# A change to a kernel

A Trainium2 kernel in raw Bass. Each change is traced through the code before it is run; then its result is given, and at the end why.

## The inputs

From the reference program:

~~~python
kernel_name = 'mk_adaln_d2_jaxref_r8_3ce3ea'
~~~

The reference program's inputs, by name, type and shape:

~~~text
L0_attn_x: float32 [16, 256, 128]
L0_attn_Wq: float32 [128, 128]
L0_attn_bq: float32 [128]
L0_attn_Wk: float32 [128, 128]
L0_attn_bk: float32 [128]
L0_attn_Wv: float32 [128, 128]
L0_attn_bv: float32 [128]
L0_attn_Wpos: float32 [128, 128]
L0_attn_Wout: float32 [128, 128]
L0_attn_bout: float32 [128]
L0_attn_u_bias: float32 [16, 8]
L0_attn_v_bias: float32 [16, 8]
L0_attn_ln_gamma: float32 [128]
L0_attn_ln_beta: float32 [128]
L0_ffn_router_w: float32 [8, 128]
L0_ffn_w_gate: float32 [8, 256, 128]
L0_ffn_w_up: float32 [8, 256, 128]
L0_ffn_w_down: float32 [8, 128, 256]
L0_c: float32 [16, 128]
L0_wmod: float32 [128, 768]
L1_attn_wq: float32 [128, 128]
L1_attn_bq: float32 [128]
L1_attn_wk: float32 [128, 128]
L1_attn_bk: float32 [128]
L1_attn_wv: float32 [128, 128]
L1_attn_bv: float32 [128]
L1_attn_wo: float32 [128, 128]
L1_attn_bo: float32 [128]
L1_ffn_w_gate: float32 [352, 128]
L1_ffn_w_up: float32 [352, 128]
L1_ffn_w_down: float32 [128, 352]
L1_c: float32 [16, 128]
L1_wmod: float32 [128, 768]
~~~

## The kernel

This version passes the check below. Parts that the changes do not touch are left out, as marked.

~~~python
from contextlib import ExitStack
import numpy as np
import concourse.bass as bass
from concourse import mybir
F32 = mybir.dt.float32
F16 = mybir.dt.float16
I32 = mybir.dt.int32
ALU = mybir.AluOpType
ACT = mybir.ActivationFunctionType
AX_X = mybir.AxisListType.X
B, T, D = 16, 256, 128
H, DH = 16, 8
N = B * T
NT = N // 128
PAIRS = NT // 2
IL = 128 // B
HID, E = 256, 8
FF = 352
NPOS = 2 * T - 1
ND = D + H
SCALE = float(DH) ** -0.5
C_POS, C_BD, C_ID, C_TOT = 0, 512, 640, 768
# ... lines 23 to 38 left out
class Chain:
    def __init__(self, eng, sem):
        self.eng, self.sem, self.n, self.base = eng, sem, 0, 0
    def __call__(self, ins):
        self.n += 1
        ins.then_inc(self.sem, 1)
        self.eng.wait_ge(self.sem, self.base + self.n)
def adaln_program(nc, a, out):
    consts = nc.inline_tensor(shape_constants(), name="shape_constants").ap()
# ... lines 48 to 52 left out
    pos_d = nc.dram_tensor("positions_split", [H, 3, DH, 512], F16, kind="Internal").ap()
# ... lines 54 to 58 left out
    def sem(name):
        return outer.enter_context(nc.semaphore(name))
    with outer:
        R1 = sb("R1", [128, N], F32, outer)
        R2 = sb("R2", [128, NT, D], F32, outer)
        CON = sb("CON", [128, C_TOT], F32, outer)
        MOD = [sb(f"MOD{l}", [128, 6, D], F32, outer) for l in range(2)]
# ... lines 66 to 68 left out
        LN = sb("LN", [128, 6, NT], F32, outer)
        PS = outer.enter_context(nc.psum_tensor("PS", [128, 8, 512], F32))
        XX = sb("XX", [128, 4 * N], F16, outer)
        YY = sb("YY", [128, 4 * N], F16, outer)
        RN = sb("RN", [E, 128], F32, outer)
        RT2 = sb("RT2", [128, 2, E], F16, outer)
        banks = [PS[:, i, :] for i in range(8)]
        XP, XC = ([XX[:, (2 * i + j) * N:(2 * i + j + 1) * N] for j in range(2)] for i in range(2))
        YP, YC = ([YY[:, (2 * i + j) * N:(2 * i + j + 1) * N] for j in range(2)] for i in range(2))
        WGN, WUN, WDN = (YY[:, N * i:N * i + N].bitcast(F32).rearrange("p (k d) -> p k d", k=16) for i in range(3))
# ... lines 79 to 87 left out
        COL = sb("COL", [128, 8], F32, at)
        CTR = sb("CTR", [128, 2, 128], F32, at)
        BVR = sb("BVR", [128, 128], F32, at)
        BOUT = sb("BOUT", [128, 128], F32, at)
        WQT, WKT, WPT, WVT, WOT = (sb(n, [128, 128], F32, at) for n in ("WQT", "WKT", "WPT", "WVT", "WOT"))
# ... lines 93 to 96 left out
        TM = [sb(f"TM{j}", [128, 288], F16, at) for j in range(2)]
# ... lines 98 to 102 left out
        P = [REG[:, 4096 * j:4096 * j + 4096] for j in range(2)]
# ... lines 104 to 109 left out
        WMOD = [P[1][:, 512 + 6 * D * l:512 + 6 * D * (l + 1)] for l in range(2)]
        WN = P[1][:, 512 + 12 * D:512 + 17 * D].rearrange("p (w d) -> p w d", w=5)
        HN = P[0].rearrange("p (n d) -> p n d", n=NT)
# ... lines 113 to 135 left out
        VN = sb("VN", [128, B, 2, 130], F32, l1)
        EX = [sb(f"EX{j}", [128, 512], F32, l1) for j in range(2)]
        RL = [sb(f"RL{j}", [128, 512], F32, l1) for j in range(2)]
        KVM = sb("KVM", [128, B, ND], F32, l1)
# ... lines 140 to 143 left out
        HN3 = sb("HN3", [128, NT, D], F32, ff)
        XQ = sb("XQ", [128, NT, D], F32, ff)
        QS = [t.bitcast(F32) for t in (XX[:, 0:2 * N], XX[:, 2 * N:4 * N])]
        AM = [sb(f"AM{j}", [128, NT * 8], F32, ff) for j in range(3)]
# ... lines 148 to 152 left out
        XT = [sb(f"XT{j}", [128, 2, 128], F32, ff) for j in range(2)]
        HT = sb("HT", [128, 2, 3, 128], F32, ff)
        YB = [sb(f"YB{j}", [128, 2, 128], F32, ff) for j in range(2)]
        pair_buffers = [[QS[j][:, 2 * FF * v:2 * FF * (v + 1)].rearrange("p (k s) -> p k s", s=16) for j in range(2)]
# ... lines 157 to 163 stand in the diff
        loop_per = [0]
        pre_ready, gap_ready, l_kkm, f_xt, f_q = (sem(s) for s in ("pre_ready", "gap_ready", "l_kkm", "f_xt", "f_q"))
        pe_prep, prep_done = sem("pe_prep"), sem("prep_done")
        h_ready, t_done, t_evac = sem("h_ready"), sem("t_done"), sem("t_evac")
        var_ready, rstd_ready = sem("var_ready"), sem("rstd_ready")
        proj, high_done, stage, v_mm, v_done = (sem(s) for s in ("proj", "high_done", "stage", "v_mm", "v_done"))
        zeroed = sem("zeroed")
        x_in = [sem(f"x_in{p}") for p in range(2)]
        y_in = [sem(f"y_in{p}") for p in range(2)]
        max_mm, max_done, neg_ready = (sem(s) for s in ("max_mm", "max_done", "neg_ready"))
        neg_in = [sem(f"neg_in{i}") for i in range(2)]
        st_mm, exp_done, pv_mm, ev_done = (sem(s) for s in ("st_mm", "exp_done", "pv_mm", "ev_done"))
        den_out, den_in, rec_ready, rec_out, rec_in, norm_done, num_out = (sem(s) for s in (
            "den_out", "den_in", "rec_ready", "rec_out", "rec_in", "norm_done", "num_out"))
        t_den_out, t_den_in, t_rec_out, t_rec_in, t_norm, t_num_out = (sem(s) for s in (
            "t_den_out", "t_den_in", "t_rec_out", "t_rec_in", "t_norm", "t_num_out"))
        o_in, o_mm, o_add = sem("o_in"), sem("o_mm"), sem("o_add")
        ld_moe, ld_l1, ld_ff = (sem(s) for s in ("ld_moe", "ld_l1", "ld_ff"))
        m_tr, m_ev, lg_mm, cmb = sem("m_tr"), sem("m_ev"), sem("lg_mm"), sem("cmb")
        gu_mm, sg_done, h_done, y_mm, acc_done = (sem(s) for s in ("gu_mm", "sg_done", "h_done", "y_mm", "acc_done"))
        l_q, l_ex, l_qd, l_kv, l_kvd, l_kk, l_kkd = (sem(s) for s in (
            "l_q", "l_ex", "l_qd", "l_kv", "l_kvd", "l_kk", "l_kkd"))
        l_nd, l_ndd, l_o, l_od = (sem(s) for s in ("l_nd", "l_ndd", "l_o", "l_od"))
        f_w, f_tr, f_ev, f_gu, f_sg, f_h, f_ht, f_hv, f_y, f_out = (sem(s) for s in (
            "f_w", "f_tr", "f_ev", "f_gu", "f_sg", "f_h", "f_ht", "f_hv", "f_y", "f_out"))
        f_ye, f_yg, x_round = sem("f_ye"), sem("f_yg"), sem("x_round")
        stored = sem("stored")
        block = outer.enter_context(nc.Block())
# ... lines 192 to 198 stand in the diff
        def key_row(b):
# ... lines 200 to 218 stand in the diff
                p = h % 2
                src = pos_d[h]
                window = bass.AP(src.tensor, src.offset, [[64, 4], [512, 3 * DH], [1, 319]])
                sp.dma_start(TB[p][0:96, 0:319], window).then_inc(x_in[p], 16)
            def maximum_positions(h):
                p = h % 2
                src = pos_d[h, 0]
                window = bass.AP(src.tensor, src.offset, [[32, 8], [512, DH], [1, 287]])
                sp.dma_start(TM[p][0:64, 0:287], window).then_inc(y_in[p], 16)
# ... lines 228 to 230 left out
            def maximum_keys(h):
                sp.dma_start(KM[h % 2][:, :], khi_d[DH * h:DH * h + DH, :].rearrange("d (n j) -> n d j", n=B))\
                    .then_inc(y_in[h % 2], 16)
            def maximum_queries(h, src):
                for s in range(8):
                    sp.dma_start(YP[h % 2][8 * (7 - s):8 * (7 - s) + 8, :].rearrange("p (b s a) -> p s b a", b=B, s=8)[:, s],
                                 src.rearrange("p (b s a) -> p s b a", b=B, s=8)[:, s]).then_inc(y_in[h % 2], 16)
            def first_position_queries(h):
                p, rows = h % 2, slice(DH * h, DH * h + DH)
                for j in range(4):
                    cols = slice(1024 * (3 - j), 1024 * (3 - j) + 1024)
                    for k, part in enumerate(PARTS):
                        to = 24 * j + 8 * k
                        sp.dma_start(XP[p][to:to + 8, cols], NAT[NAT_QV + part][rows, cols]).then_inc(x_in[p], 16)
            def first_content_queries(h):
                p, rows = h % 2, slice(DH * h, DH * h + DH)
                for w in range(4):
                    for k, part in enumerate(PARTS):
                        to = 24 * w + 8 * k
                        sp.dma_start(XC[p][to:to + 8, :].rearrange("p (c w i) -> p w c i", c=4, w=4)[:, w],
                                     NAT[NAT_QU + part][rows, :].rearrange("p (c w i) -> p w c i", c=4, w=4)[:, w]).then_inc(x_in[p], 16)
            def score_queries(h):
                p = h % 2
                both, high = qv_d[h].rearrange("k d x -> (k d) x"), qv_d[h, 0]
                for j in range(4):
                    cols = slice(1024 * (3 - j), 1024 * (3 - j) + 1024)
                    sp.dma_start(XP[p][24 * j:24 * j + 16, cols], both[:, cols]).then_inc(x_in[p], 16)
                    sp.dma_start(XP[p][24 * j + 16:24 * j + 24, cols], high[:, cols]).then_inc(x_in[p], 16)
                both, high = (t.rearrange("p (c w i) -> p w c i", c=4, w=4)
                              for t in (qu_d[h].rearrange("k d x -> (k d) x"), qu_d[h, 0]))
                xc = XC[p][:, :].rearrange("p (c w i) -> p w c i", c=4, w=4)
                for w in range(4):
                    sp.dma_start(xc[24 * w:24 * w + 16, w], both[:, w]).then_inc(x_in[p], 16)
                    sp.dma_start(xc[24 * w + 16:24 * w + 24, w], high[:, w]).then_inc(x_in[p], 16)
            sp.wait_ge(prep_done, 4)
# ... lines 266 to 278 stand in the diff
                                 NAT[NAT_K + part][DH * h:DH * h + DH, :].rearrange("p (w x) -> p w x", w=4)).then_inc(k_first, 16)
            sp.wait_ge(khi_first, 16)
            for h in range(2):
                maximum_keys(h)
            sp.wait_ge(high_done, 16)
            maximum_queries(0, NQB[0:DH, :])
            sp.wait_ge(stage, 16)
# ... lines 286 to 288 left out
            sp.wait_ge(stage, 24)
# ... lines 290 to 342 left out
            sp.wait_ge(zeroed, 14)
            for k, w in enumerate(("gate", "up")):
                src = a["L1_ffn_w_" + w]
                at0 = 384 * k
                sp.dma_start(FN[:, at0:at0 + 256].rearrange("p (c d) -> p c d", c=2),
                             src[0:256, :].rearrange("(c p) d -> p c d", p=128)).then_inc(ld_ff, 16)
                sp.dma_start(FN[0:96, at0 + 256:at0 + 384], src[256:FF, :]).then_inc(ld_ff, 16)
            sp.dma_start(FN[:, 768:768 + FF], a["L1_ffn_w_down"]).then_inc(ld_ff, 16)
            with sp.Fori(0, NT // 4) as c:
                sp.wait_ge(f_out, 2 * c + 2)
                for l in range(IL):
                    sp.dma_start(out_tok[l][:, bass.ds(4 * c, 4), :],
                                 R2[B * l:B * (l + 1), bass.ds(4 * c, 4), :]).then_inc(stored, 16)
# ... lines 356 to 380 stand in the diff
                gp.tensor_tensor(bias, bias, gate, ALU.mult).then_inc(bias_done, 1)
                gp.wait_ge(bias_done, done)
                for c in range(8):
                    t = x[:, 4 * c:4 * c + 4, :]
                    last = gp.tensor_tensor(t, t, bias.unsqueeze(1).to_broadcast([128, 4, D]), ALU.add)
                last.then_inc(bias_done, 1)
                gp.wait_ge(bias_done, done + 1)
            def residual(products, x, tmp, done):
                for c in range(8):
# ... lines 390 to 406 stand in the diff
            gp.wait_ge(stage, 24)
            for part in range(2):
                gp.dma_start(qv_d[1:H, part], NAT[NAT_QV + part][DH:128, :]).then_inc(qv_out, 16)
# ... lines 410 to 415 stand in the diff
                gp.wait_ge(den_out, 16 * (h + 1))
                gp.dma_start(RC[h % 2][:, :], den_d[h % 2].rearrange("(p x) -> p x", p=128)).then_inc(den_in, 16)
            def normalise(h):
                p = h % 2
# ... lines 420 to 426 left out
                gp.tensor_tensor(EV[p], EV[p], RB[p], ALU.mult).then_inc(norm_done, 1)
                gp.wait_ge(norm_done, h + 1)
                for g in range(4):
                    gp.dma_start(R1[DH * h:DH * h + DH, :].rearrange("p (c g x) -> p c g x", c=4, g=4)[:, :, g],
# ... lines 431 to 434 left out
            residual(o_mul, R2, TMP, o_add)
# ... lines 436 to 447 left out
            gp.memset(FN[:, :], 0.0).then_inc(zeroed, 1)
# ... lines 449 to 451 left out
            for c in range(4):
                k = slice(BLOCKS * c, BLOCKS * (c + 1))
                gp.wait_ge(x_round, c + 1)
                gp.tensor_tensor(XQ[:, :, :].rearrange("p n (k s) -> p (n k) s", s=16)[:, k],
                                 QS[0][:, :].rearrange("p (k s) -> p k s", s=16)[:, k],
                                 AM[2][:, k].unsqueeze(2).to_broadcast([128, BLOCKS, 16]), ALU.mult).then_inc(h_ready, 2)
            def output(m, v):
# ... lines 459 to 462 left out
                x = R2[:, bass.ds(2 * m, 2), :]
                gp.tensor_tensor(x, x, YB[v][:, :, :], ALU.add).then_inc(f_out, 1)
            def scale_hidden(m, v):
                gp.wait_ge(f_round, m + 1)
                q = HQ[v][:, :, :].rearrange("p u (k s) -> p (u k) s", s=16)
                gp.tensor_tensor(q, pair_buffers[v][0],
                                 pair_buffers[v][4].unsqueeze(2).to_broadcast([128, 2 * FF // 16, 16]), ALU.mult).then_inc(f_q, 1)
            gp.sem_inc(f_q, 1)
# ... lines 471 to 478 left out
        @block.scalar
        def _(act):
            A = nc.scalar.activation
# ... lines 482 to 503 stand in the diff
                    A(NQB[:, :].rearrange("p (b i) -> p b i", b=B)[:, :, 32 * chunk:32 * chunk + 32],
# ... lines 505 to 510 stand in the diff
                act.dma_start(row[:, half], NEG[half][:, :]).then_inc(neg_in[half], 16)
            def content_rows(h, src, batches):
# ... lines 513 to 519 stand in the diff
            shift_row(0, 0)
            shift_row(0, 1)
            for h in range(H):
                for u in range(8):
# ... lines 524 to 532 left out
                    A(P[jt][:, 1024 * up:1024 * up + 1024].rearrange("p (k x) -> p k x", k=2), ST[u % 2], ACT.Exp).then_inc(exp_done, 1)
# ... lines 534 to 543 left out
            for c in range(12):
# ... lines 545 to 547 left out
                A(W2[w][:, 0, k4, :], t, ACT.Copy, scale=WS).then_inc(m_ev, 1)
            act.wait_ge(m_tr, 13)
            A(RT2[:, 0, :], banks[4][:, 0:E], ACT.Copy, scale=WS).then_inc(m_ev, 1)
            act.wait_ge(num_out, 64 * (H - 1))
            act.wait_ge(t_num_out, 64)
            for c in range(8):
                if c >= 2:
                    act.wait_ge(o_mm, c - 1)
                A(OB[c % 2].rearrange("p (q a b) -> p q a b", q=4, a=8), NUM[:, c % 2::2, c // 2], ACT.Copy).then_inc(o_in, 1)
            centre(3, R2, HN1, centred)
            for c in range(8):
                act.wait_ge(t_done, 8 + c + 1)
                cols = slice(512 * c, 512 * c + 512)
                A(XH[:, 0, cols], banks[4 + c % 2][:, :], ACT.Copy)
                A(R1[:, cols], banks[4 + c % 2][:, :], ACT.Copy).then_inc(t_evac, 1)
            act.wait_ge(gap_ready, 1)
            A(M1[2][:, :, :], M1[2][:, :, :], ACT.Exp).then_inc(cmb, 1)
            def high_hidden(tc, k):
                act.wait_ge(hb_done, 16 * tc + k + 3)
                act.wait_ge(y_mm, 8 * tc + k // 2 + 1)
                A(HH[k % 4][:, 0, :], HB[k % 2][:, :], ACT.Copy).then_inc(hi_done, 1)
            with act.Fori(0, 8) as tc:
                for k in range(16):
                    act.wait_ge(gu_mm, 16 * tc + k + 1)
                    act.wait_ge(hb_done, 16 * tc + k + 1)
                    A(SG[k % 2][:, :], banks[k % 2][:, :], ACT.Silu, scale=1.0 / WS).then_inc(sg_done, 1)
# ... lines 574 to 577 left out
            for c in range(8):
                act.wait_ge(t_done, 16 + c + 1)
                A(R1[:, 512 * c:512 * c + 512], banks[4 + c % 2][:, :], ACT.Copy).then_inc(t_evac, 1)
            act.wait_ge(ld_l1, 128)
            for c in range(8):
# ... lines 583 to 585 left out
                A(EX[c % 2][:, :], banks[c % 2][:, :], ACT.Exp, bias=BQ1[:, 0:1]).then_inc(l_ex, 1)
            for c in range(16):
# ... lines 588 to 591 left out
                A(EX[c % 2][:, 0:256].rearrange("p (j d) -> p j d", j=2), KN[:, c, :, :], ACT.Exp).then_inc(l_ex, 1)
            for c in range(8):
                act.wait_ge(l_tr, c + 1)
                A(R1_bi[:, 2 * c:2 * c + 2, :], banks[6 + c % 2].rearrange("p (b i) -> p b i", b=2), ACT.Copy).then_inc(l_ev, 1)
            centre(5, R2, HN3, centred)
            def evacuate_x(chunks):
                for c in chunks:
                    act.wait_ge(t_done, 24 + c + 1)
                    A(R1[:, 512 * c:512 * c + 512], banks[4 + c % 2][:, :], ACT.Copy).then_inc(t_evac, 1)
            evacuate_x(range(6))
            def stationary(m, v):
                A(XT[v][:, :, :], R1[:, bass.ds(256 * m, 256)].rearrange("p (u t) -> p u t", u=2), ACT.Copy).then_inc(f_xt, 1)
            def evacuate_output(m, v):
# ... lines 605 to 607 left out
                A(YB[v][:, :, :], PS[:, 6:8, 0:128], ACT.Copy).then_inc(f_ye, 1)
            def silu_gate(m):
                act.wait_ge(f_gu, m + 1)
                A(SGP[:, :, :], gate_up[:, :, 0], ACT.Silu).then_inc(f_sg, 1)
            def evacuate_hidden(m):
# ... lines 613 to 616 left out
                A(HT[0:96, :, 2, :], t[0:96, :, 2], ACT.Copy).then_inc(f_hv, 1)
            act.sem_inc(f_hv, 1)
            act.sem_inc(f_ye, 1)
            act.wait_ge(t_evac, 30)
# ... lines 621 to 624 left out
            act.wait_ge(t_evac, 32)
# ... lines 626 to 644 left out
                if m + 3 < PAIRS:
                    stationary(m + 3, (m + 1) % 2)
                evacuate_output(m, m % 2)
        @block.tensor
# ... lines 649 to 669 stand in the diff
                    if c >= 2:
                        pe.wait_ge(t_evac, 8 * k + c - 1)
# ... lines 672 to 680 stand in the diff
                mm(bank, (WKT, WQT, WQT)[kind][:, :],
# ... lines 682 to 687 stand in the diff
                    pe.wait_ge(v_done, c - 1)
                for j in range(4):
                    b, jt = 2 * c + j // 2, j % 2
                    last = mm(banks[6 + c % 2][:, 128 * j:128 * j + 128],
                              R1_bi[:, b, 128 * jt:128 * jt + 128], WVT[:, :], start=True, stop=True)
                last.then_inc(v_mm, 1)
            pe.wait_ge(stage, 24)
            pe.wait_ge(v_done, 8)
            def maximum_scores(h, kk):
# ... lines 697 to 701 left out
                yp = YP[p][:, :].rearrange("p (m a) -> p a m", a=32)
                yc = YC[p][:, :].rearrange("p (m a) -> p a m", a=32)
                for half in range(2):
                    a = 2 * kk + half
                    o = banks[4 + kk % 2][:, T * half:T * half + T]
                    mm(o, yp[:, a], TM[p][:, 31 - a:31 - a + T], start=True, stop=False)
# ... lines 708 to 762 left out
            for c in range(12):
                if c >= 2:
                    pe.wait_ge(w_low, c - 1)
                src = (WGN, WUN, WDN)[c // 4]
# ... lines 767 to 780 left out
            pe.wait_ge(t_evac, 16)
# ... lines 782 to 808 left out
            pe.sem_inc(y_mm, 2)
# ... lines 810 to 823 left out
            pe.wait_ge(t_evac, 24)
            pe.wait_ge(ld_l1, 128)
            for c in range(8):
                if c >= 2:
                    pe.wait_ge(l_qd, c - 1)
                mm(banks[c % 2], L1W[:, 0, :], R1[:, 512 * c:512 * c + 512], start=True, stop=True).then_inc(l_q, 1)
# ... lines 830 to 889 left out
            pe.sem_inc(f_y, 1)
            pe.sem_inc(f_ht, 1)
# ... lines 892 to 899 left out
            def hidden_and_down(m, v):
# ... lines 901 to 909 left out
                for u in range(2):
                    for c in range(3):
                        k = (128, 128, 96)[c]
                        last = mm(banks[6 + u][:, 0:128], HT[0:k, u, c, :], WD1[0:k, c, :], start=(c == 0), stop=(c == 2))
# ... lines 914 to 916 left out
            pe.wait_ge(t_evac, 32)
# ... lines 918 to 923 left out
            hidden_and_down(PAIRS - 1, 1)
        @block.vector
        def _(ve):
            TT, TS, STT = nc.vector.tensor_tensor, nc.vector.tensor_scalar, nc.vector.scalar_tensor_tensor
# ... lines 928 to 935 stand in the diff
                me, mo = STAT[:, tiles, 1], STAT[:, tiles, 4]
                mean, var, t = LN[:, 0, tiles], LN[:, 1, tiles], LN[:, 4, tiles]
                TT(t, me, mo, ALU.subtract)
                TT(mean, me, mo, ALU.add)
                step(TT(var, STAT[:, tiles, 2], STAT[:, tiles, 5], ALU.add))
                TS(mean, mean, -0.5, None, ALU.mult)
                step(TT(t, t, t, ALU.mult))
                step(TS(t, t, 0.25, 1e-5, ALU.mult, ALU.add))
                STT(var, var, 1.0 / D, t, ALU.mult, ALU.add).then_inc(var_ready, 1)
            def scaled(order, dst, scale):
                for c in range(8):
# ... lines 947 to 990 stand in the diff
            for c in range(24):
                kind, chunk, bank = projection(c)
                cols = slice(512 * chunk, 512 * chunk + 512)
# ... lines 994 to 999 stand in the diff
                TT(VB[:, 2 * c:2 * c + 2, :, :, 0:DH], banks[6 + c % 2].rearrange("p (b j h e) -> p b j h e", b=2, j=2, e=DH),
                   BVR[:, :].rearrange("p (h e) -> p h e", e=DH).unsqueeze(1).unsqueeze(1).to_broadcast([128, 2, 2, H, DH]),
                   ALU.add).then_inc(v_done, 1)
# ... lines 1003 to 1007 left out
            def negate(h, half):
                ve.wait_ge(max_done, 16 * h + 8 * half + 8)
                if h:
                    ve.wait_ge(neg_in[half], 16 * h)
                TS(NEG[half][:, :], MX[h % 2][:, 16 * half:16 * half + 16], -1.0, None, ALU.mult).then_inc(neg_ready, 1)
# ... lines 1013 to 1040 left out
            def weights_low(chunks):
                for c in chunks:
# ... lines 1043 to 1045 left out
                    STT(W2[w][:, 1, k4, :], t, WS, W2[w][:, 0, k4, :], ALU.mult, ALU.subtract).then_inc(w_low, 1)
# ... lines 1047 to 1053 left out
            TT(EV[p_end], EV[p_end], RB[p_end], ALU.mult).then_inc(t_norm, 1)
            weights_low(range(8, 12))
            ve.wait_ge(m_ev, 13)
            STT(RT2[:, 1, :], banks[4][:, 0:E], WS, RT2[:, 0, :], ALU.mult, ALU.subtract).then_inc(w_low, 1)
            def gate_projection(c, bank, gate, tmp, product, added):
                if c >= 2:
                    ve.wait_ge(added, c - 1)
                TT(tmp.rearrange("p (n d) -> p n d", n=4), bank.rearrange("p (n d) -> p n d", n=4),
                   gate.unsqueeze(1).to_broadcast([128, 4, D]), ALU.mult).then_inc(product, 1)
            for c in range(8):
                ve.wait_ge(o_mm, c + 1)
# ... lines 1065 to 1071 stand in the diff
                ve.wait_ge(t_evac, 8 + c + 1)
                cols = slice(512 * c, 512 * c + 512)
                TT(XH[:, 1, cols], R1[:, cols], XH[:, 0, cols], ALU.subtract).then_inc(x_high, 1)
            ve.wait_ge(pool, E)
            ve.wait_ge(lg_mm, 1)
            lg = banks[6].rearrange("p (n s e) -> p s n e", s=2, e=E)
            step(TS(LG[0][:, :, :], lg[:, 0], 1.0 / WS, None, ALU.mult))
            step(STT(LG[0][:, :, :], lg[:, 1], 1.0 / WS, LG[0][:, :, :], ALU.mult, ALU.add))
            def best(src, onehot, top, rank):
                step(nc.vector.tensor_reduce(top[:, :, 0], src[:, :, :], AX_X, ALU.max))
                step(TT(onehot[:, :, :], src[:, :, :], top[:, :, :].to_broadcast(wide), ALU.is_ge))
                step(TT(LG[2][:, :, :], onehot[:, :, :], RANK[:, :, :], ALU.mult))
                step(nc.vector.tensor_reduce(rank[:, :, 0], LG[2][:, :, :], AX_X, ALU.max))
                step(TT(onehot[:, :, :], LG[2][:, :, :], rank[:, :, :].to_broadcast(wide), ALU.is_equal))
            best(LG[0], LG[1], M1[0], M1[1])
            step(STT(LG[0][:, :, :], LG[1][:, :, :], -3.0e38, LG[0][:, :, :], ALU.mult, ALU.add))
            best(LG[0], LG[3], M1[2], M1[3])
            TT(M1[2][:, :, :], M1[2][:, :, :], M1[0][:, :, :], ALU.subtract).then_inc(gap_ready, 1)
            ve.wait_ge(cmb, 1)
            step(TS(M1[4][:, :, :], M1[2][:, :, :], 1.0, None, ALU.add))
# ... lines 1092 to 1107 left out
            def hidden_product(tc, k):
# ... lines 1109 to 1111 left out
                STT(HB[k % 2][:, :], banks[2 + k % 2], 1.0 / WS, SG[k % 2][:, :], ALU.mult, ALU.mult).then_inc(hb_done, 1)
            def low_hidden(tc, k):
                ve.wait_ge(hi_done, 16 * tc + k + 1)
                TT(HH[k % 4][:, 1, :], HB[k % 2][:, :], HH[k % 4][:, 0, :], ALU.subtract).then_inc(h_done, 1)
            def finish(tc):
                weigh(tc, E - 1)
                ve.wait_ge(acc_done, 8 * tc + 10)
                TT(ACC2[:, :, :], ACC[:, :, :], MOD[0][:, 5, :].unsqueeze(1).to_broadcast([128, 4, D]), ALU.mult).then_inc(cmbt, 1)
                ve.wait_ge(cmbt, 3 * tc + 2)
                x4 = R2[:, bass.ds(4 * tc, 4), :]
                TT(x4, x4, ACC2[:, :, :], ALU.add).then_inc(cmbt, 1)
            def chunk(tc, first):
# ... lines 1124 to 1139 left out
            chunk(0, True)
            with ve.Fori(1, 8) as tc:
                chunk(tc, False)
            weigh(7, E - 2)
# ... lines 1144 to 1150 stand in the diff
                STT(dst, e, 1.0, r, ALU.min, ALU.add).then_inc(done, 1)
            for c in range(8):
                ve.wait_ge(l_ex, c + 1)
                step(TS(RL[c % 2][:, :], banks[c % 2], BQ1[:, 0:1], 0.0, ALU.add, ALU.max))
                feature_map(QT[:, 512 * c:512 * c + 512], EX[c % 2][:, :], RL[c % 2][:, :], l_qd)
            def keys_values(b):
                ve.wait_ge(l_kv, b + 1)
                kv = banks[2 + b % 2].rearrange("p (j s d) -> p j s d", j=2, s=2)
                for s, dst in enumerate((KN[:, b, :, :], VN[:, b, :, 0:128])):
                    TT(dst, kv[:, :, s, :], BKV[:, 128 * s:128 * s + 128].unsqueeze(1).to_broadcast([128, 2, 128]),
                       ALU.add).then_inc(l_kvd, 1)
            def key_features(b):
                r = RL[b % 2][:, 0:256].rearrange("p (j d) -> p j d", j=2)
                ve.wait_ge(l_kvd, 2 * b + 2)
                step(TS(r, KN[:, b, :, :], 0.0, None, ALU.max))
# ... lines 1166 to 1169 left out
            for b in range(B):
# ... lines 1171 to 1173 left out
            for b in range(B):
                ve.wait_ge(l_kkm, b + 1)
                TT(KVM[:, b, 0:D], banks[4 + b % 2][:, 0:128], blockdiag, ALU.mult).then_inc(l_kkd, 1)
                TS(KVM[:, b, D:], blockdiag[:, 0:D:DH], banks[4 + b % 2][:, 128:129], None, ALU.mult).then_inc(l_kkd, 1)
            for c in range(8):
# ... lines 1179 to 1185 left out
                step(TS(z, nd[:, :, :, D:], 1e-6, None, ALU.add))
                step(nc.vector.reciprocal(z, z))
                TT(CT[c % 2][:, :].rearrange("p (b j h e) -> p b j h e", b=2, j=2, e=DH),
                   nd[:, :, :, 0:D].rearrange("p b j (h e) -> p b j h e", e=DH),
                   z.unsqueeze(4).to_broadcast([128, 2, 2, H, DH]), ALU.mult).then_inc(l_ndd, 1)
            for c in range(8):
                ve.wait_ge(l_o, c + 1)
                gate_projection(c, banks[4 + c % 2], MOD[1][:, 2, :], CT[c % 2][:, :], l_mul, l_od)
            def quantise(x, m, s, am, step=step):
                shape = list(x.shape)
                inv, scale = (v.unsqueeze(len(shape) - 1).to_broadcast(shape) for v in am[1:3])
                step(nc.vector.tensor_reduce(am[0], x, AX_X, ALU.max, apply_absolute_value=True))
                step(TS(am[2], am[0], float(np.float32(1.0) / np.float32(6.0)), 1e-12, ALU.mult, ALU.max))
                step(nc.vector.reciprocal(am[1], am[2]))
                step(STT(m, x, 2.0 ** -23 - 1.0, inv, ALU.mult, ALU.mult))
                step(TS(s.bitcast(I32), m.bitcast(I32), 0x40800000, 0x0B400000, ALU.bitwise_and, ALU.bitwise_or))
                step(STT(m, s, 1.5 * 2 ** 22, m, ALU.max, ALU.add))
# ... lines 1203 to 1209 stand in the diff
                t = [QS[j][:, 0:16 * nb].rearrange("p (k s) -> p k s", s=16) for j in range(2)]
                rounded, scale = quantise(w, t[0], t[1], [AM[j][:, 0:nb] for j in range(3)])
                step(rounded)
                step(TT(w, t[0], scale, ALU.mult))
            ve.sem_inc(f_w, 1)
# ... lines 1215 to 1217 left out
            nc.vector.tensor_copy(WD1[:, 0:2, :], banks[2][:, 0:256].rearrange("p (c d) -> p c d", c=2)).then_inc(f_ev, 1)
            nc.vector.tensor_copy(WD1[0:96, 2, :], banks[2][0:96, 256:384]).then_inc(f_ev, 1)
            scaled(3, HN3, MOD[1][:, 4, :])
            w = HN3[:, :, :].rearrange("p n (k s) -> p (n k) s", s=16)
# ... lines 1222 to 1228 stand in the diff
            loop_step = Chain(ve, loop_dve)
            steps_hidden, steps_pair = 6, 6
            def hidden(m, v, before):
                loop_step.n, loop_step.base = 0, before
# ... lines 1233 to 1236 left out
                TT(HQ[v][:, :, :], SGP[:, :, :], gate_up[:, :, 1], ALU.mult).then_inc(f_h, 1)
# ... lines 1238 to 1265 left out
~~~

## The check

Each version is built for the chip and then run in the instruction-level simulator with its race detector on. The run must end, and the outputs must be finite and agree with the reference within bounds. A version can fail by a data race, a semaphore race, a deadlock, NaN or inf, wrong values, a read of memory that it has not written, or a refusal by the build. The simulator fills memory that was never written with NaN and refuses most reads of bytes that still belong to an earlier tile.

## Change 1, to the kernel above

~~~diff
--- before.py
+++ after.py
@@ -157,7 +157,9 @@
                         + [AM[j][:, 2 * FF // 16 * v:2 * FF // 16 * (v + 1)] for j in range(3)] for v in range(2)]
         gate_up = PS[:, 0:4, 0:FF].rearrange("p (u w) f -> p u w f", w=2)
         ff.close()
-        ld_x, ld_con, ld_w, ld_c, ld_col = (sem(s) for s in ("ld_x", "ld_con", "ld_w", "ld_c", "ld_col"))
+        ld_con, ld_pos, ld_w, ld_col = (sem(s) for s in ("ld_con", "ld_pos", "ld_w", "ld_col"))
+        ld_x = [sem(f"ld_x{q}") for q in range(4)]
+        ld_c = [sem(f"ld_c{l}") for l in range(2)]
         dve, pool, act_s, pe_s = sem("dve_step"), sem("pool_step"), sem("act_step"), sem("pe_step")
         khi_first, k_first, khi_out, k_out, qvb_out, qv_out, qu_out, pos_out, ones_set, w_low, hb_done, hi_done, x_high, f_round, l_tr, l_ev, root_done, centred, scale_done, mod_ready, bias_done, o_mul, l_mul = (sem(s) for s in ("khi_first", "k_first", "khi_out", "k_out", "qvb_out", "qv_out", "qu_out", "pos_out", "ones_set", "w_low", "hb_done", "hi_done", "x_high", "f_round", "l_tr", "l_ev", "root_done", "centred", "scale_done", "mod_ready", "bias_done", "o_mul", "l_mul"))
         cmbt, loop_dve = sem("cmbt"), sem("loop_dve")
@@ -192,7 +194,11 @@
         x_tok = a["L0_attn_x"].rearrange("b (n l) d -> l b n d", l=IL)
         out_tok = out.rearrange("b (n l) d -> l b n d", l=IL)
         def projection(c):
-            return c // 8, c % 8, banks[(0, 1, 2, 3, 4, 5)[c % 6]]
+            kind, chunk = (1, c) if c < 4 else (0, c - 4) if c < 12 else (1, c - 8) if c < 16 else (2, c - 16)
+            return kind, chunk, banks[c % 6]
+        NORMS = ((1, 0), (1, 1), (1, 2), (2, 0), (1, 3), (2, 1), (2, 2), (2, 3))
+        def turn(norm, q):
+            return NORMS.index((norm, q)) + 1
         PARTS = (0, 1, 0)
         X_FIRST, X_LOADS = (16 * (12 + 12 + 2), 16 * (8 + 8 + 2)), 16 * (8 + 8 + 2)
         Y_LOADS = 16 * (8 + 16 + 2)
@@ -200,19 +206,27 @@
             return 8 * (4 * (b % 4) + b // 4)
         @block.sync
         def _(sp):
-            sp.dma_start(CON[:, :], consts).then_inc(ld_con, 16)
-            for l in range(2):
-                sp.dma_start(CTR[0:16, l, :], a[f"L{l}_c"]).then_inc(ld_c, 16)
-                sp.dma_start(WMOD[l], a[f"L{l}_wmod"]).then_inc(ld_c, 16)
-            for l in range(IL):
-                sp.dma_start(R2[B * l:B * (l + 1), :, :], x_tok[l]).then_inc(ld_x, 16)
+            sp.dma_start(CON[:, C_BD:], consts[:, C_BD:]).then_inc(ld_con, 16)
+            def modulation_operands(l):
+                sp.dma_start(CTR[0:16, l, :], a[f"L{l}_c"]).then_inc(ld_c[l], 16)
+                sp.dma_start(WMOD[l], a[f"L{l}_wmod"]).then_inc(ld_c[l], 16)
+            def quarter(q):
+                for l in range(IL):
+                    sp.dma_start(R2[B * l:B * (l + 1), 8 * q:8 * q + 8, :], x_tok[l][:, 8 * q:8 * q + 8]).then_inc(ld_x[q], 16)
+            modulation_operands(0)
+            quarter(0)
+            quarter(1)
+            modulation_operands(1)
+            quarter(2)
             for i, w in enumerate(("Wq", "Wk", "Wv", "Wpos", "Wout")):
                 sp.dma_start(WN[:, i, :], a["L0_attn_" + w]).then_inc(ld_w, 16)
+            quarter(3)
             for i, v in enumerate(("bq", "bk", "u_bias", "v_bias", "ln_gamma", "ln_beta")):
                 src = a["L0_attn_" + v]
                 src = src.rearrange("(p o) -> p o", o=1) if len(src.shape) == 1 else \
                     src.rearrange("h (d o) -> (h d) o", o=1)
                 sp.dma_start(COL[:, i:i + 1], src).then_inc(ld_col, 16)
+            sp.dma_start(CON[:, :C_BD], consts[:, :C_BD]).then_inc(ld_pos, 16)
             for dst, v in ((BVR, "bv"), (BOUT, "bout")):
                 sp.dma_start(dst[:, :], a["L0_attn_" + v].partition_broadcast(128)).then_inc(ld_col, 16)
             def positions(h):
@@ -266,13 +280,13 @@
             for k, part in enumerate((0, 0, 1)):
                 sp.dma_start(pos_d[:, k, :, 0:NPOS], PT[:, part, 0:NPOS]).then_inc(pos_out, 16)
             sp.wait_ge(pos_out, 48)
-            sp.wait_ge(zeroed, 10)
+            sp.wait_ge(zeroed, 13)
             for h in range(2):
                 positions(h)
                 maximum_positions(h)
-            sp.wait_ge(high_done, 8)
+            sp.wait_ge(high_done, 12)
             sp.dma_start(khi_d[0:2 * DH, :], NAT[NAT_K][0:2 * DH, :]).then_inc(khi_first, 16)
-            sp.wait_ge(stage, 8)
+            sp.wait_ge(stage, 12)
             for h in range(2):
                 for k, part in enumerate((0, 0, 1)):
                     sp.dma_start(k4_d[h, :, k].rearrange("w d x -> d w x"),
@@ -356,25 +370,29 @@
             sp.wait_ge(stored, 16 * IL * (NT // 4))
         @block.gpsimd
         def _(gp):
-            for t in (*YP, *YC, *XP, *XC):
+            gp.memset(LN[:, 5, :], -0.5).then_inc(zeroed, 1)
+            for t in (*YP, *YC, *TM):
                 gp.memset(t[:, :].bitcast(F32), 0.0).then_inc(zeroed, 1)
-            for t in TM:
-                gp.memset(t[:, :].bitcast(F32), 0.0).then_inc(zeroed, 1)
-            gp.memset(LN[:, 5, :], -0.5).then_inc(zeroed, 1)
-            gp.wait_ge(zeroed, 11)
+            gp.wait_ge(zeroed, 7)
             for t in KC:
                 gp.memset(t[96:97, :, :], 1.0).then_inc(zeroed, 1)
-            gp.wait_ge(zeroed, 13)
+            gp.wait_ge(zeroed, 9)
+            def quarter_root(n, q):
+                tiles = slice(8 * q, 8 * q + 8)
+                gp.wait_ge(var_ready, turn(n, q))
+                gp.tensor_tensor(LN[:, 2, tiles], LN[:, 1, tiles], LN[:, 5, tiles], ALU.pow).then_inc(root_done, 1)
+                gp.wait_ge(root_done, turn(n, q))
+                gp.tensor_tensor(LN[:, 3, tiles], LN[:, 0, tiles], LN[:, 2, tiles], ALU.mult).then_inc(rstd_ready, 1)
             def inverse_root(n):
                 for half in range(2):
                     tiles = slice(NT // 2 * half, NT // 2 * (half + 1))
-                    gp.wait_ge(var_ready, 2 * n - 1 + half)
+                    gp.wait_ge(var_ready, 2 * n + 3 + half)
                     gp.tensor_tensor(LN[:, 2, tiles], LN[:, 1, tiles], LN[:, 5, tiles], ALU.pow).then_inc(root_done, 1)
-                    gp.wait_ge(root_done, 2 * n - 1 + half)
+                    gp.wait_ge(root_done, 2 * n + 3 + half)
                     gp.tensor_tensor(LN[:, 3, tiles], LN[:, 0, tiles], LN[:, 2, tiles], ALU.mult).then_inc(rstd_ready, 1)
             def shifted(order, dst, shift, ready):
                 for c in range(8):
-                    gp.wait_ge(scale_done, 8 * order + c + 1)
+                    gp.wait_ge(scale_done, 8 * (order - 1) + c + 1)
                     t = dst[:, 4 * c:4 * c + 4, :]
                     gp.tensor_tensor(t, t, shift.unsqueeze(1).to_broadcast([128, 4, D]), ALU.add).then_inc(ready, 1)
             def residual_bias(bias, gate, x, done):
@@ -390,17 +408,15 @@
                     gp.wait_ge(products, c + 1)
                     gp.tensor_tensor(R2[:, 4 * c:4 * c + 4, :], tmp[c % 2].rearrange("p (n d) -> p n d", n=4),
                                      x[:, 4 * c:4 * c + 4, :], ALU.add).then_inc(done, 1)
+            for n, q in NORMS:
+                quarter_root(n, q)
+            for t in (*XP, *XC):
+                gp.memset(t[:, :].bitcast(F32), 0.0).then_inc(zeroed, 1)
             gp.memset(V[:, :], 1.0).then_inc(ones_set, 1)
-            inverse_root(1)
-            gp.wait_ge(mod_ready, 1)
-            shifted(0, HN, MOD[0][:, 0, :], pre_ready)
-            inverse_root(2)
-            gp.wait_ge(h_ready, 8)
-            residual_bias(BOUT[:, :], MOD[0][:, 2, :], R2, 1)
             rest = slice(2 * DH, 128)
-            gp.wait_ge(high_done, 8)
+            gp.wait_ge(high_done, 12)
             gp.dma_start(khi_d[rest, :], NAT[NAT_K][rest, :]).then_inc(khi_out, 16)
-            gp.wait_ge(stage, 8)
+            gp.wait_ge(stage, 12)
             for k, part in enumerate((0, 0, 1)):
                 for w in range(4):
                     gp.dma_start(k4_d[2:H, w, k], NAT[NAT_K + part][rest, 1024 * w:1024 * w + 1024]).then_inc(k_out, 16)
@@ -410,6 +426,10 @@
             for part in range(2):
                 gp.dma_start(qu_d[1:H, part], NAT[NAT_QU + part][DH:128, :]).then_inc(qu_out, 16)
             gp.dma_start(qvb_d[rest, :], NQB[rest, :]).then_inc(qvb_out, 16)
+            gp.wait_ge(mod_ready, 1)
+            gp.wait_ge(h_ready, 8)
+            gp.wait_ge(ld_col, 128)
+            residual_bias(BOUT[:, :], MOD[0][:, 2, :], R2, 1)
             def sums_to_dram(h):
                 gp.wait_ge(ev_done, h + 1)
                 gp.dma_start(den_d[h % 2].rearrange("(g x) -> g x", g=4), EV[h % 2][DH:128:32, :]).then_inc(den_out, 16)
@@ -482,22 +502,18 @@
             act.wait_ge(pe_prep, 1)
             for l in range(2):
                 A(CTR[:, l, 0:16], banks[l][:, 0:16], ACT.Silu).then_inc(act_s, 1)
-            def centre(k, src, dst, done, before=0):
-                for n in range(NT):
-                    if n % (NT // 2) == 0:
-                        act.wait_ge(rstd_ready, 2 * k - 1 + n // (NT // 2))
-                    last = A(dst[:, n, :], src[:, n, :], ACT.Identity, bias=LN[:, 3, n:n + 1], scale=LN[:, 2, n:n + 1])
-                    if n % 4 == 3:
+            def centre_quarter(n, q, src, done):
+                act.wait_ge(rstd_ready, turn(n, q))
+                for t in range(8 * q, 8 * q + 8):
+                    last = A(HN[:, t, :], src[:, t, :], ACT.Identity, bias=LN[:, 3, t:t + 1], scale=LN[:, 2, t:t + 1])
+                    if t % 4 == 3:
                         last.then_inc(done, 1)
-            act.wait_ge(ld_x, 128)
-            centre(1, R2, HN, centred)
-            centre(2, HN, HN, h_ready)
-            act.wait_ge(ld_col, 128)
-            for c in range(8):
-                act.wait_ge(t_done, c + 1)
-                A(R1[:, 512 * c:512 * c + 512], banks[4 + c % 2][:, :], ACT.Identity,
-                  bias=COL[:, 5:6], scale=COL[:, 4:5]).then_inc(t_evac, 1)
-            for c in range(24):
+            def transposed_quarter(q):
+                for c in (2 * q, 2 * q + 1):
+                    act.wait_ge(t_done, c + 1)
+                    A(R1[:, 512 * c:512 * c + 512], banks[4 + c % 2][:, :], ACT.Identity,
+                      bias=COL[:, 5:6], scale=COL[:, 4:5]).then_inc(t_evac, 1)
+            def projected(c):
                 kind, chunk, bank = projection(c)
                 act.wait_ge(proj, c + 1)
                 if kind == 1:
@@ -505,6 +521,33 @@
                       bank.rearrange("p (i b) -> p b i", b=B), ACT.Identity, bias=VEC3[:, 1:2])
                 A(NAT[2 * kind][:, 512 * chunk:512 * chunk + 512], bank, ACT.Identity,
                   bias=VEC3[:, kind:kind + 1]).then_inc(high_done, 1)
+            def centre(k, src, dst, done, before=0):
+                for n in range(NT):
+                    if n % (NT // 2) == 0:
+                        act.wait_ge(rstd_ready, 2 * k + 3 + n // (NT // 2))
+                    last = A(dst[:, n, :], src[:, n, :], ACT.Identity, bias=LN[:, 3, n:n + 1], scale=LN[:, 2, n:n + 1])
+                    if n % 4 == 3:
+                        last.then_inc(done, 1)
+            for q in range(3):
+                act.wait_ge(ld_x[q], 128)
+                centre_quarter(1, q, R2, centred)
+            centre_quarter(2, 0, HN, h_ready)
+            act.wait_ge(ld_x[3], 128)
+            centre_quarter(1, 3, R2, centred)
+            act.wait_ge(ld_col, 128)
+            transposed_quarter(0)
+            centre_quarter(2, 1, HN, h_ready)
+            projected(0)
+            projected(1)
+            transposed_quarter(1)
+            centre_quarter(2, 2, HN, h_ready)
+            projected(2)
+            projected(3)
+            transposed_quarter(2)
+            centre_quarter(2, 3, HN, h_ready)
+            transposed_quarter(3)
+            for c in range(4, 24):
+                projected(c)
             def shift_row(n, half):
                 act.wait_ge(neg_ready, 2 * n + half + 1)
                 row = XC[n % 2][96:97, :].rearrange("p (m t a) -> p t m a", t=2, a=16)
@@ -513,7 +556,7 @@
                 for b in batches:
                     act.dma_start(YC[h % 2][key_row(b):key_row(b) + 8, T * b:T * b + T],
                                   src[:, T * b:T * b + T]).then_inc(y_in[h % 2], 16)
-            act.wait_ge(zeroed, 10)
+            act.wait_ge(zeroed, 13)
             act.wait_ge(high_done, 24)
             for h in range(2):
                 content_rows(h, NAT[NAT_QU][DH * h:DH * h + DH, :], range(B))
@@ -649,21 +692,19 @@
         def _(pe):
             mm, tr = nc.tensor.matmul, nc.tensor.transpose
             pe.wait_ge(ld_con, 16)
-            pe.wait_ge(ld_c, 64)
             for l in range(2):
+                pe.wait_ge(ld_c[l], 16)
                 last = tr(banks[l][:, 0:16], CTR[0:16, l, :], ident[0:16, 0:16])
             last.then_inc(pe_prep, 1)
             pe.wait_ge(prep_done, 1)
             for l in range(2):
+                pe.wait_ge(ld_c[l], 32)
                 mm(banks[2 * l], CTR[:, l, :], WMOD[l][:, 0:512], start=True, stop=True)
-                last = mm(banks[2 * l + 1][:, 0:256], CTR[:, l, :], WMOD[l][:, 512:768], start=True, stop=True)
-            last.then_inc(pe_prep, 1)
+                mm(banks[2 * l + 1][:, 0:256], CTR[:, l, :], WMOD[l][:, 512:768], start=True, stop=True).then_inc(pe_prep, 1)
             pe.wait_ge(ld_w, 80)
             for i in range(4):
                 last = tr(banks[6][:, 128 * i:128 * i + 128], WN[:, i, :], ident)
             tr(banks[7][:, 0:128], WN[:, 4, :], ident).then_inc(pe_prep, 1)
-            pe.wait_ge(prep_done, 3)
-            mm(banks[7][:, 0:NPOS], WPT[:, :], CON[:, C_POS:C_POS + NPOS], start=True, stop=True).then_inc(pe_prep, 1)
             def transposes(k, src, chunks=range(8)):
                 for c in chunks:
                     pe.wait_ge(h_ready, 8 * k + c + 1)
@@ -672,9 +713,7 @@
                     for j in range(4):
                         last = tr(banks[4 + c % 2][:, 128 * j:128 * j + 128], src[:, 4 * c + j, :], ident)
                     last.then_inc(t_done, 1)
-            transposes(0, HN)
-            pe.wait_ge(t_evac, 8)
-            for c in range(24):
+            def project(c):
                 kind, chunk, bank = projection(c)
                 if c >= 6:
                     pe.wait_ge(stage, c - 5)
@@ -682,6 +721,19 @@
                    (R1_bi[:, 8 * (chunk % 2) + chunk // 2:8 * (chunk % 2) + chunk // 2 + 5:4, :],
                     R1[:, 512 * chunk:512 * chunk + 512], R1_bi[:, 2 * chunk:2 * chunk + 2, :])[kind],
                    start=True, stop=True).then_inc(proj, 1)
+            for q in range(4):
+                transposes(0, HN, (2 * q, 2 * q + 1))
+                if q == 0:
+                    pe.wait_ge(prep_done, 3)
+                if q < 2:
+                    pe.wait_ge(t_evac, 2 * q + 2)
+                    project(2 * q)
+                    project(2 * q + 1)
+            pe.wait_ge(ld_pos, 16)
+            mm(banks[7][:, 0:NPOS], WPT[:, :], CON[:, C_POS:C_POS + NPOS], start=True, stop=True).then_inc(pe_prep, 1)
+            pe.wait_ge(t_evac, 8)
+            for c in range(4, 24):
+                project(c)
             pe.wait_ge(prep_done, 4)
             for c in range(8):
                 if c >= 2:
@@ -928,8 +980,9 @@
             step = Chain(ve, dve)
             ve.sem_inc(hb_done, 2)
             ve.sem_inc(acc_done, 2)
-            def statistics(src, half):
-                tiles = slice(NT // 2 * half, NT // 2 * (half + 1))
+            def half_tiles(half):
+                return slice(NT // 2 * half, NT // 2 * (half + 1))
+            def statistics(src, tiles):
                 for n in range(tiles.start, tiles.stop):
                     last = nc.vector.bn_stats(STAT[:, n, :], src[:, n, :])
                 step(last)
@@ -947,44 +1000,65 @@
                     ve.wait_ge(centred, 8 * order + c + 1)
                     t = dst[:, 4 * c:4 * c + 4, :]
                     TT(t, t, scale.unsqueeze(1).to_broadcast([128, 4, D]), ALU.mult).then_inc(scale_done, 1)
-            ve.wait_ge(ld_x, 128)
-            for half in range(2):
-                statistics(R2, half)
-            ve.wait_ge(act_s, 2)
-            for l in range(2):
-                last = nc.vector.tensor_copy(CTR[:, l, 16:128].rearrange("p (r b) -> p r b", b=16),
-                                             CTR[:, l, 0:16].unsqueeze(1).to_broadcast([128, 7, 16]))
-            last.then_inc(prep_done, 1)
-            ve.wait_ge(pe_prep, 2)
-            for l in range(2):
+            def input_statistics(q):
+                ve.wait_ge(ld_x[q], 128)
+                statistics(R2, slice(8 * q, 8 * q + 8))
+            def modulated(q):
+                scale, shift = (MOD[0][:, m, :].unsqueeze(1).to_broadcast([128, 4, D]) for m in (1, 0))
+                for c in (2 * q, 2 * q + 1):
+                    t = HN[:, 4 * c:4 * c + 4, :]
+                    ve.wait_ge(centred, c + 1)
+                    last = TT(t, t, scale, ALU.mult)
+                step(last)
+                for c in (2 * q, 2 * q + 1):
+                    t = HN[:, 4 * c:4 * c + 4, :]
+                    last = TT(t, t, shift, ALU.add)
+                step(last)
+            def modulation(l):
+                ve.wait_ge(pe_prep, 2 + l)
                 nc.vector.tensor_copy(MOD[l][:, 0:4, :], banks[2 * l].rearrange("p (m d) -> p m d", m=4))
                 step(nc.vector.tensor_copy(MOD[l][:, 4:6, :], banks[2 * l + 1][:, 0:256].rearrange("p (m d) -> p m d", m=2)))
                 for m in (1, 4):
-                    step(TS(MOD[l][:, m, :], MOD[l][:, m, :], 1.0, None, ALU.add))
+                    last = TS(MOD[l][:, m, :], MOD[l][:, m, :], 1.0, None, ALU.add)
+                step(last)
+            def gates(l):
                 for m in (2, 5):
                     gate, sign = MOD[l][:, m, :], LNS[:, :]
                     step(TS(sign, gate, 0.0, 2.0, ALU.is_ge, ALU.mult))
                     step(STT(gate, gate, -1.0, gate, ALU.mult, ALU.max))
                     step(TS(gate, gate, 0.25, None, ALU.max))
                     step(STT(gate, sign, -1.0, gate, ALU.add, ALU.mult))
+            ve.wait_ge(act_s, 2)
+            for l in range(2):
+                last = nc.vector.tensor_copy(CTR[:, l, 16:128].rearrange("p (r b) -> p r b", b=16),
+                                             CTR[:, l, 0:16].unsqueeze(1).to_broadcast([128, 7, 16]))
+            last.then_inc(prep_done, 1)
+            input_statistics(0)
+            input_statistics(1)
+            modulation(0)
+            modulated(0)
+            input_statistics(2)
+            statistics(HN, slice(0, 8))
+            modulation(1)
+            modulated(1)
+            input_statistics(3)
+            statistics(HN, slice(8, 16))
             ve.wait_ge(ld_col, 128)
             step(TT(VEC3[:, 1:2], COL[:, 0:1], COL[:, 3:4], ALU.add))
             step(TT(VEC3[:, 2:3], COL[:, 0:1], COL[:, 2:3], ALU.add))
             step(TS(VEC3[:, 1:3], VEC3[:, 1:3], SCALE, None, ALU.mult))
             nc.vector.tensor_copy(VEC3[:, 0:1], COL[:, 1:2]).then_inc(prep_done, 1)
-            ve.sem_inc(mod_ready, 1)
-            scaled(0, HN, MOD[0][:, 1, :])
-            for half in range(2):
-                ve.wait_ge(pre_ready, 4 * half + 4)
-                statistics(HN, half)
-            ve.wait_ge(pe_prep, 3)
+            ve.wait_ge(pe_prep, 4)
             nc.vector.tensor_copy(WPT[:, :], banks[6][:, 384:512])
             TS(WQT[:, :], banks[6][:, 0:128], SCALE, None, ALU.mult)
             nc.vector.tensor_copy(WKT[:, :], banks[6][:, 128:256])
             nc.vector.tensor_copy(WVT[:, :], banks[6][:, 256:384])
             step(nc.vector.tensor_copy(WOT[:, :], banks[7][:, 0:128]))
             ve.sem_inc(prep_done, 1)
-            ve.wait_ge(pe_prep, 4)
+            for q in (2, 3):
+                modulated(q)
+                statistics(HN, slice(8 * q, 8 * q + 8))
+            ve.wait_ge(pe_prep, 5)
             step(nc.vector.tensor_copy(PT[:, 0, 0:NPOS], banks[7][:, 0:NPOS]))
             step(TT(PT[:, 1, 0:NPOS], banks[7][:, 0:NPOS], PT[:, 0, 0:NPOS], ALU.subtract))
             ve.sem_inc(prep_done, 1)
@@ -994,6 +1068,9 @@
                 ve.wait_ge(high_done, c + 1)
                 STT(NAT[2 * kind + 1][:, cols], bank, VEC3[:, kind:kind + 1], NAT[2 * kind][:, cols],
                     ALU.add, ALU.subtract).then_inc(stage, 1)
+            for l in range(2):
+                gates(l)
+            ve.sem_inc(mod_ready, 1)
             ve.wait_ge(ones_set, 1)
             for c in range(8):
                 ve.wait_ge(v_mm, c + 1)
@@ -1065,7 +1142,7 @@
                 gate_projection(c, banks[2 + c % 2], MOD[0][:, 2, :], TMP[c % 2], o_mul, o_add)
             for half in range(2):
                 ve.wait_ge(o_add, 4 * half + 4)
-                statistics(R2, half)
+                statistics(R2, half_tiles(half))
             scaled(1, HN1, MOD[0][:, 4, :])
             wide = [128, NT, E]
             for c in range(8):
@@ -1144,7 +1221,7 @@
             finish(7)
             ve.wait_ge(cmbt, 24)
             for half in range(2):
-                statistics(R2, half)
+                statistics(R2, half_tiles(half))
             scaled(2, HN2, MOD[1][:, 1, :])
             ve.wait_ge(ld_l1, 128)
             def feature_map(dst, e, r, done):
@@ -1203,7 +1280,7 @@
                 return STT(m, s, 1.5 * 2 ** 22, m, ALU.max, ALU.subtract), scale
             for half in range(2):
                 ve.wait_ge(l_od, 4 * half + 4)
-                statistics(R2, half)
+                statistics(R2, half_tiles(half))
             ve.wait_ge(ld_ff, 80)
             for lo, nb in ((0, 48), (768, FF // 16)):
                 w = FN[:, lo:lo + 16 * nb].rearrange("p (k s) -> p k s", s=16)
@@ -1222,7 +1299,7 @@
             BLOCKS = NT * D // 16 // 4
             for c in range(4):
                 k = slice(BLOCKS * c, BLOCKS * (c + 1))
-                ve.wait_ge(pre_ready, 8 + 2 * c + 2)
+                ve.wait_ge(pre_ready, 2 * c + 2)
                 t = [QS[j][:, :].rearrange("p (k s) -> p k s", s=16)[:, k] for j in range(2)]
                 rounded, scale = quantise(w[:, k], t[0], t[1], [AM[j][:, k] for j in range(3)])
                 rounded.then_inc(x_round, 1)
~~~

### Trace

1. Hunks in order.
   - Semaphores: `ld_c` becomes two, `ld_x` four, `ld_pos` is new.
   - `projection` is reordered, with bank c%6. `NORMS` and `turn` are new.
   - Sync: CON is split, loads go by quarter, and the `zeroed`, `high_done` and `stage` thresholds change.
   - GpSimd: memsets are reordered, `quarter_root` is new, and `residual_bias` moves later. The bases of `inverse_root` and `shifted` change.
   - Scalar: `centre_quarter`, `transposed_quarter` and `projected` are interleaved.
   - Tensor: `ld_c[l]` is waited at 16 and then 32, `pe_prep` gains an increment, and transposes interleave with projections.
   - Vector: quarter statistics, `modulated`, split `modulation` and late `gates`. The `pre_ready` base drops by 8.

2. `NORMS` against the vector order. `var_ready` rises through input_statistics(0)=1, (1)=2, (2)=3, HN tiles 0..7=4, input 3=5, HN 8..15=6, then the loop gives 7 and 8. `turn` gives (1,0)=1, (1,1)=2, (1,2)=3, (2,0)=4, (1,3)=5, (2,1)=6, (2,2)=7, (2,3)=8. GpSimd iterates the same list, so `root_done` and `rstd_ready` agree. Later norms use 2n+3+half: n=3 gives 9 and 10, right after 8.

3. Could the interleaving deadlock? Vector `modulated(0)` needs `centred` 2, which ACT raises after `rstd_ready` 1.
   - ACT's (1,2) needs turn 3, which Vector reaches after `modulated(0)`. ACT's (2,0) needs turn 4, and (1,3) needs turn 5, which follows `modulated(1)` at `centred` 4.
   - Vector then waits `pe_prep` 4. PE raises 1 (CTR transposes), 2 and 3 (modulation products) and 4 (weight transposes), all before its first `h_ready` wait.
   - PE's project(0) needs `prep_done` 3, raised after the WOT copy, and `t_evac` 2 from transposed_quarter(0).
   - PE's chunk 2 needs `h_ready` 3, from centre_quarter(2,1) at turn 6, which Vector has passed.
   - The last `pe_prep` is 5, and Vector waits 5 before copying PT. No cycle appears.

4. PSUM banks. Modulation l uses banks 2l and 2l+1. project(0..3) write banks 0..3 after `prep_done` 3, behind both stepped `modulation` copies. Transposes use banks 4 and 5, and project(4) follows `t_evac` 8. Bank 7 is rewritten for positions only after `prep_done` 3, which follows the read into WOT. Closed.

5. Projection order: c=0..3 is kind 1 chunks 0..3, c=4..11 is kind 0 chunks 0..7, c=12..15 is kind 1 chunks 4..7, c=16..23 is kind 2. `high_done` 12 therefore means all K high parts and 16 all of NQB; `stage` 12, 16 and 24 agree. The early products use `R1[:, 512 * chunk:...]` with chunks 0, 1 after `t_evac` 2 and chunks 2, 3 after 4. NAT is now written while HN is still in use; the line that places NAT is left out, so nothing is claimed there.

6. `zeroed`: 1 for LN, 6 for YP, YC and TM give 7; two for KC give 9; four for XP and XC give 13. The later FN memset gives 14, as `sp.wait_ge(zeroed, 14)` expects. Sync and ACT now wait 13 before filling X or Y regions.

7. LN reuse: is LN[:,0..3] of tiles 0..7 overwritten while ACT reads it as bias and scale? statistics(HN, 0..7) follows `ve.wait_ge(centred, c + 1)` for c=0,1, raised by the ACT instructions that read those columns. Closed. `residual_bias` changes R2 only after `h_ready` 8, past every first centring.

8. Loads. Each `ld_x[q]` gets eight DMAs of 16 and is waited at 128, its full total. `ld_pos` has one DMA, waited at 16. `ld_con` now has one DMA covering columns from 512, which include `ident`; the position columns are read only after `ld_pos`. `ld_col` gets 6 + 2 DMAs and is waited at 128.

9. `ld_c[l]` gets two DMAs, issued back to back by `modulation_operands`:
   `sp.dma_start(CTR[0:16, l, :], a[f"L{l}_c"]).then_inc(ld_c[l], 16)`
   `sp.dma_start(WMOD[l], a[f"L{l}_wmod"]).then_inc(ld_c[l], 16)`
   Sync places no wait between them, so the total is 32 with both in flight. PE now does `pe.wait_ge(ld_c[l], 16)` and then `tr(banks[l][:, 0:16], CTR[0:16, l, :], ident[0:16, 0:16])`. Can 16 be reached without CTR having landed?

10. Both DMAs come from one queue, but the Trainium skill's DMA page says completion is not FIFO per issuing engine. It also says that with two DMAs in flight sharing one semaphore, a wait for the first count can be filled by the second's early engine completions. CTR and WMOD may each contribute part of 16. The wait meant for CTR can therefore be met by increments from WMOD.

11. Does another line order them? Before this wait PE has only `pe.wait_ge(ld_con, 16)`, which covers an earlier independent DMA. The removed line `pe.wait_ge(ld_c, 64)` was the full count of four loads and left no choice of increments. The later `pe.wait_ge(ld_c[l], 32)` is the full total and safe for WMOD, but it comes after the transpose has read CTR. Nothing closes the suspicion for l=0, nor for l=1.

12. The consequence on an adverse schedule would be PE reading CTR during its load, a data race on the same bytes. It is downstream of the ambiguous wait. That ambiguity exists on every schedule, because two unordered increments can satisfy the wait for 16.

13. Late `gates`: they rewrite MOD slots 2 and 5 with steps, then `ve.sem_inc(mod_ready, 1)`; GpSimd waits for it before using `MOD[0][:, 2, :]`. Early users read only slots 0 and 1, whose +1 is stepped. Closed.

14. Weighing: bank order, counts and progress hold on the printed lines. The standing fault is the partial wait at 16 on `ld_c[l]`, shared by two concurrent DMAs and met near the start of the kernel. The forecast is a semaphore race reported at that wait, ahead of the possible data race on CTR. The remaining doubt is whether the detector treats same-queue DMA increments as ordered.

Verdict before the run: it fails with a semaphore race (chance of passing: 13 in 100).

### Result

The version failed with a semaphore race.

~~~text
SemaphoreRace: PE (I-2663) waits for semaphore $108 ld_c0 >= 16, which can be met by SP (I-53) (incremented it to 16) and also by SP (I-54) (incremented it to 32): on hardware the wait may pass after either.
~~~

## Trying a fix

Steps 9 to 11 found this fault: I-53 is the CTR load and I-54 the WMOD load, both on `ld_c0`, and PE's I-2663 is the wait for 16 before the transpose. The repair tried here counts the two loads apart, for both layers.

~~~diff
--- before.py
+++ after.py
@@ -161,4 +161,5 @@
         ld_x = [sem(f"ld_x{q}") for q in range(4)]
         ld_c = [sem(f"ld_c{l}") for l in range(2)]
+        ld_m = [sem(f"ld_m{l}") for l in range(2)]
         dve, pool, act_s, pe_s = sem("dve_step"), sem("pool_step"), sem("act_step"), sem("pe_step")
         khi_first, k_first, khi_out, k_out, qvb_out, qv_out, qu_out, pos_out, ones_set, w_low, hb_done, hi_done, x_high, f_round, l_tr, l_ev, root_done, centred, scale_done, mod_ready, bias_done, o_mul, l_mul = (sem(s) for s in ("khi_first", "k_first", "khi_out", "k_out", "qvb_out", "qv_out", "qu_out", "pos_out", "ones_set", "w_low", "hb_done", "hi_done", "x_high", "f_round", "l_tr", "l_ev", "root_done", "centred", "scale_done", "mod_ready", "bias_done", "o_mul", "l_mul"))
@@ -210,5 +211,5 @@
             def modulation_operands(l):
                 sp.dma_start(CTR[0:16, l, :], a[f"L{l}_c"]).then_inc(ld_c[l], 16)
-                sp.dma_start(WMOD[l], a[f"L{l}_wmod"]).then_inc(ld_c[l], 16)
+                sp.dma_start(WMOD[l], a[f"L{l}_wmod"]).then_inc(ld_m[l], 16)
             def quarter(q):
                 for l in range(IL):
@@ -699,5 +700,5 @@
             pe.wait_ge(prep_done, 1)
             for l in range(2):
-                pe.wait_ge(ld_c[l], 32)
+                pe.wait_ge(ld_m[l], 16)
                 mm(banks[2 * l], CTR[:, l, :], WMOD[l][:, 0:512], start=True, stop=True)
                 mm(banks[2 * l + 1][:, 0:256], CTR[:, l, :], WMOD[l][:, 512:768], start=True, stop=True).then_inc(pe_prep, 1)
~~~

Each `ld_c[l]` and `ld_m[l]` now receives one DMA of 16 and is waited at 16, its full total, so no other load can fill either wait. Two more semaphores are allocated, which should fit. The order of loads is kept and no wait cycle is added. The main doubt is a second fault hidden so far: NAT is written while HN is live, its placement is left out, and several buffers are now filled at other times. Chance of passing: 66 in 100.

The patched version passed the check.

The pass confirms that giving WMOD its own semaphore removes the reported race, and neither a NAT fault nor any other fault feared in the forecast showed; the patched version was not run on a chip. The patch cures the fault: `ld_c[l]` and `ld_m[l]` each count one load. It gives up no overlap and no part of the change, and takes two more semaphores. Layer 1 was mended with it, though no run tested that part alone.

## Why change 1 failed

An intermediate count tells nothing about which of two loads in flight has landed. The message applies that rule, and the Trainium skill's DMA page gives the ground: completion is not FIFO per issuing engine, and early engine completions of the later DMA can fill the count. A chip could therefore transpose CTR before it has landed (not run). Before the change, `pe.wait_ge(ld_c, 64)` asked for all four loads and so protected the transposes.

The trace in hindsight. The forecast was right. Steps 9 to 11 decided it, and they hold. The result settles the doubt in step 14: the check does not take increments from two DMAs of one queue as ordered for a partial wait. The possible CTR data race of step 12 was not reported; in the patched version `pe.wait_ge(ld_c[l], 16)` is a full total and closes it. Step 5 left the placement of NAT open because its line is left out; the patched version passed with that placement unchanged.

To carry over. When a DMA wait asks for less than its semaphore's full total, check that each increment it does not count is ordered after the wait, or after the increments that it does count. If one is not, give that DMA its own semaphore, issue it only after the counted ones have landed, or wait for a count that includes it.
